# A change to a kernel

A Trainium2 kernel in Tile. Each change is traced through the code before it is run; then its result is given, and at the end why.

## The inputs

From the reference program:

~~~python
kernel_name = 'mk_adj_resnorm_d2_adj_256_068f74'
~~~

The reference program's inputs, by name, type and shape:

~~~text
x: float32 [2708, 256]
adj: float32 [2708, 2708]
L0_gnn_W1: float32 [64, 256]
L0_gnn_W2: float32 [64, 64]
L0_gnn_W3: float32 [64, 256]
L0_gnn_U1: float32 [2, 256, 256]
L0_gnn_U2: float32 [2, 256, 256]
L0_gnn_ln_g: float32 [256]
L0_gnn_ln_b: float32 [256]
L1_gnn_W: float32 [4, 256, 64]
L1_gnn_a: float32 [4, 128, 1]
~~~

## The kernel

This version passes the check below. Parts that the changes do not touch are left out, as marked.

~~~python
from contextlib import ExitStack
import concourse.bass as bass
import concourse.tile as tile
from concourse import mybir
from concourse.masks import make_identity
from concourse._compat import with_exitstack
F32 = mybir.dt.float32
BF16 = mybir.dt.bfloat16
I32 = mybir.dt.int32
AF = mybir.ActivationFunctionType
ALU = mybir.AluOpType
AX = mybir.AxisListType
PSUM = bass.MemoryType.PSUM
P = 128
TOP_P = 0.9
LN_EPS = 1e-5
NEG_SLOPE = 0.2
CHUNK = 512
CHUNKS_0, SORTED_0 = 16, 56
CHUNKS_1, SORTED_1 = 28, 48
SEGS = 7
GUESS = (-15.51493, 1.904322, -0.01908268)
STEP = (0.8376, 6.606, 0.9177, 3.68, 3.28)
JUMP = (0.665, 13.0, 0.2)
NARROW = 26.0
SPEND_BETWEEN, SPEND_1 = 7, (7, 6, 7, 7, 6, 7)
HELD, WAITING = 6, 4
LN2 = 0.6931471805599453
Z_LOW, Z_HIGH = 1e-25, 1e30
# ... lines 30 to 46 left out
):
    nc = tc.nc
    N, D = x.shape
    DA = w1T.shape[1]
    STEPS = u1T.shape[0]
    H, _, FO = gat_w.shape
    DC = D // P
    NT = (N + P - 1) // P
# ... lines 55 to 58 left out
    HT = NT // 2
    groups = []
    for t in range(NT):
        if groups and len(groups[-1]) < 4 and rows[groups[-1][0]] == rows[t]:
            groups[-1].append(t)
        else:
            groups.append([t])
    assert STEPS == 2 and DC == 2 and DA == 64 and H * FO == D
    const = ctx.enter_context(tc.tile_pool(name="const", bufs=1))
    small = ctx.enter_context(tc.tile_pool(name="small", bufs=4))
    def by_tile(dst, src, nt0=0, nt1=NT):
        t = nt0
        while t < nt1:
            u = t
            while u < nt1 and rows[u] == rows[t]:
                u += 1
            nc.sync.dma_start(
                dst[: rows[t], t - nt0 : u - nt0, :],
                src[off[t] : off[u]].rearrange("(t p) d -> p t d", p=rows[t]),
            )
            t = u
    xe = const.tile([P, NT, D + 1], F32, name="xe")
    nc.gpsimd.memset(xe[:, :, D : D + 1], 1.0)
    wx = const.tile([P, DC, D + 2 * H], F32, name="wx")
    ident = const.tile([P, P], F32, name="ident")
    make_identity(nc, ident)
    minus_half = const.tile([P, 1], F32, name="minus_half")
    nc.gpsimd.memset(minus_half, -0.5)
    sb, tj, s_src = (const.tile([P, NT, H], F32, name=k) for k in ("sb", "tj", "s_src"))
    kept = ctx.enter_context(tc.tile_pool(name="kept", bufs=1, space=bass.MemoryType.DRAM))
    vd = [kept.tile([P, D], F32, name=f"v_{t}") for t in range(NT)]
    bad = const.tile([1, 1], I32, name="bad")
    g_sb = const.tile([P, D], F32, name="g_sb")
    b_sb = const.tile([P, D], F32, name="b_sb")
    LATE = 4
    x_late = const.tile([P, LATE, D], F32, name="x_late")
    engines = {nc.tensor.engine, nc.scalar.engine, nc.vector.engine, nc.gpsimd.engine}
    def load_x(dst):
        step = 4
        for t0 in range(0, NT, step):
            by_tile(dst[:, t0:, 0:D], x, t0, min(t0 + step, NT))
    def layernorm(dst, src, m):
        st = small.tile([P, 6], F32, name="ln_st")
        nc.vector.bn_stats(st[:m], src)
        mv = small.tile([P, 2], F32, name="ln_mv")
        nc.vector.bn_aggr(mv[:m], st[:m])
        ve = small.tile([P, 1], F32, name="ln_ve")
        nc.vector.tensor_scalar(ve[:m], mv[:m, 1:2], LN_EPS, None, op0=ALU.add)
        rs = small.tile([P, 1], F32, name="ln_rs")
        nc.gpsimd.tensor_tensor(rs[:m], ve[:m], minus_half[:m], op=ALU.pow)
        yield
        nc.vector.tensor_scalar(
            dst, src, mv[:m, 0:1], rs[:m], op0=ALU.subtract, op1=ALU.mult
        )
    def sources(t, pool, room, queue=nc.sync):
        m = rows[t]
        tp = room()
        for c in range(DC):
            nc.tensor.transpose(tp[:, c, :m], xe[:m, t, c * P : (c + 1) * P], ident[:m, :m])
        xT = pool.tile([P, DC, P], F32, name="xT")
        nc.scalar.copy(xT[:, :, :m], tp[:, 0:DC, :m])
        yield
        wp = room().rearrange("p a b -> p (a b)")
        for c in range(DC):
            nc.tensor.matmul(
                wp[:m, : D + 2 * H], xT[:, c, :m], wx[:, c, :],
                start=(c == 0), stop=(c == DC - 1),
            )
        nc.scalar.activation(sb[:m, t, :], wp[:m, D : D + H], AF.Exp)
        nc.scalar.activation(tj[:m, t, :], wp[:m, D : D + H], AF.Exp, scale=NEG_SLOPE - 1.0)
        nc.scalar.copy(s_src[:m, t, :], wp[:m, D + H : D + 2 * H])
        vt = pool.tile([P, D], F32, name="cs")
        for h in range(H):
            cols = slice(h * FO, (h + 1) * FO)
            nc.scalar.activation(
                vt[:m, cols], wp[:m, cols], AF.Copy, scale=sb[:m, t, h : h + 1]
            )
        queue.dma_start(vd[t][:m], vt[:m])
    def norms(t, xt):
        m = rows[t]
        hh = xe[:m, t, 0:D]
        yield from layernorm(hh, hh, m)
        nc.gpsimd.tensor_mul(hh, hh, g_sb[:m])
        nc.gpsimd.tensor_add(hh, hh, xt[:m])
        yield
        yield from layernorm(hh, hh, m)
        yield
        if t < NT - LATE:
            yield
    GT = 8
    spans = [list(range(g, min(g + GT, NT))) for g in range(0, NT, GT)]
    GW = GT * rows[0]
    assert all(rows[t] == rows[span[0]] for span in spans for t in span)
    shared = [
        kept.tile([len(span) * H, rows[span[0]]], F32, name=f"shared{g}")
        for g, span in enumerate(spans)
    ]
    line = const.tile([GT * H, P], F32, name="line")
    def share(g, tr):
        span, m = spans[g], rows[spans[g][0]]
        k = len(span) * H
        nc.tensor.transpose(
            tr[:k, 0, :m],
            s_src[:m, span[0] : span[-1] + 1, :].rearrange("p t h -> p (t h)"), ident[:m, :m],
        )
        nc.scalar.activation(line[:k, :m], tr[:k, 0, :m], AF.Exp, scale=1.0 - NEG_SLOPE)
        nc.sync.dma_start(shared[g], line[:k, :m])
    def spread(g, r):
        lines = shared[g].rearrange("(t h) m -> h t m", h=H)
        n = len(spans[g]) * rows[spans[g][0]]
        for k in range(2):
            for h in range(2):
                nc.sync.dma_start(
                    r[k][:, h, :n].rearrange("p (t m) -> p t m", t=len(spans[g])),
                    lines[2 * k + h].partition_broadcast(P),
                )
    def room(pool):
        return [
            pool.tile([P, N], F32, name="e")[:, : 2 * GW].rearrange("p (h i) -> p h i", h=2)
            for _ in range(2)
        ]
    def turned(e, m, n, pool, ps, copy):
        grp = groups[n]
        tr = ps.tile([P, 4, P], F32, name="tr")
        for q, t in enumerate(grp):
            nc.tensor.transpose(
                tr[: rows[t], q, :m], e[:m, off[t] : off[t + 1]], ident[:m, :m]
            )
        eT = pool.tile([P, 4, P], F32, name="eT")
        k = rows[grp[0]]
        copy(eT[:k, : len(grp), :m], tr[:k, : len(grp), :m])
        return eT
    def weigh(acc, ahead, m, value, turn_next, between=None):
        for n, grp in enumerate(groups):
            eT, ahead = ahead, turn_next(n + 1)
            for q, t in enumerate(grp):
                nc.tensor.matmul(
                    acc, eT[: rows[t], q, :m], value(t),
                    start=(t == 0), stop=(t == NT - 1),
                )
            if between:
                between(n)
        return ahead
    def general_layer0():
        with ExitStack() as l0:
            rowp = l0.enter_context(tc.tile_pool(name="rowp", bufs=2))
            w0 = l0.enter_context(tc.tile_pool(name="w0", bufs=1))
            w1_sb = w0.tile([P, DC, DA], F32, name="w1_sb")
            w3_sb = w0.tile([P, DC, DA], F32, name="w3_sb")
            w2_sb = w0.tile([P, DA], F32, name="w2_sb")
            u_sb = w0.tile([P, STEPS, 2, DC, D], F32, name="u_sb")
# ... lines 210 to 217 left out
            NB = 24
            halves = w0.tile([P, NB], F32, name="halves")
            for k in range(NB):
                nc.gpsimd.memset(halves[:, k : k + 1], 2.0 ** (-k))
            keep = l0.enter_context(tc.tile_pool(name="keep", bufs=1))
            ep = l0.enter_context(tc.tile_pool(name="ep", bufs=2))
            wk = l0.enter_context(tc.tile_pool(name="wk", bufs=1))
            tpp = l0.enter_context(tc.tile_pool(name="tpp", bufs=4))
            adjp = l0.enter_context(tc.tile_pool(name="adjp", bufs=2))
            ps_lg = l0.enter_context(tc.tile_pool(name="ps_lg", bufs=2, space=PSUM))
            ps_tr = l0.enter_context(tc.tile_pool(name="ps_tr", bufs=2, space=PSUM))
            ps_ac = l0.enter_context(tc.tile_pool(name="ps_ac", bufs=2, space=PSUM))
            ps_sm = l0.enter_context(tc.tile_pool(name="ps_sm", bufs=2, space=PSUM))
            qT = keep.tile([P, N], F32, name="qT")
            kT = keep.tile([P, N], F32, name="kT")
            xf1 = keep.tile([P, NT, D], F32, name="xf1")
            xa1 = keep.tile([P, NT, D], F32, name="xa1")
            rinv = keep.tile([P, NT], F32, name="rinv")
            def project(s, t, src):
                m = rows[t]
                lo, hi = s * DA, (s + 1) * DA
                tp = ps_sm.tile([P, DC, P], F32, name="sm")
                for c in range(DC):
                    nc.tensor.transpose(tp[:, c, :m], src[:m, c * P : (c + 1) * P], ident[:m, :m])
                xT = rowp.tile([P, DC, P], F32, name="xT")
                nc.scalar.copy(xT[:, :, :m], tp[:, :, :m])
                pj = ps_sm.tile([P, 3, P], F32, name="sm")
# ... lines 245 to 250 left out
                h1 = rowp.tile([P, P], F32, name="h1")
                nc.scalar.copy(h1[lo:hi, :m], pj[lo:hi, 0, :m])
                nc.scalar.copy(kT[lo:hi, off[t] : off[t + 1]], pj[lo:hi, 1, :m])
                nc.tensor.matmul(
                    pj[lo:hi, 2, :m], w2_sb[lo:hi, :], h1[lo:hi, :m], start=True, stop=True
                )
                nc.scalar.copy(qT[lo:hi, off[t] : off[t + 1]], pj[lo:hi, 2, :m])
            def scores(s, t):
                m = rows[t]
                lo, hi = s * DA, (s + 1) * DA
                e = ep.tile([P, N], F32, name="e")
                for c0, w in chunks:
                    lg = ps_lg.tile([P, CHUNK], F32, name="lg")
                    nc.tensor.matmul(
                        lg[:m, :w], qT[lo:hi, off[t] : off[t + 1]], kT[lo:hi, c0 : c0 + w],
                        start=True, stop=True,
                    )
                    nc.scalar.copy(e[:m, c0 : c0 + w], lg[:m, :w])
                nmx = small.tile([P, 1], F32, name="nmx")
                nc.vector.tensor_reduce(nmx[:m], e[:m], axis=AX.X, op=ALU.max, negate=True)
                z = small.tile([P, 1], F32, name="z")
                nc.scalar.activation(e[:m], e[:m], AF.Exp, bias=nmx[:m], accum_out=z[:m])
                tau = small.tile([P, 1], F32, name="tau")
                nc.vector.tensor_scalar(tau[:m], z[:m], TOP_P, None, op0=ALU.mult)
                return e, tau
            def top_p(t, e, tau):
                m = rows[t]
                cand = small.tile([P, 1], F32, name="cand")
                mass = small.tile([P, 1], F32, name="mass")
                hit = small.tile([P, 1], F32, name="hit")
                nc.vector.memset(cand, 2.0 ** (-15 + 8))
                def evaluate():
                    scr = wk.tile([P, N], F32, name="scr")
                    nc.vector.scalar_tensor_tensor(
                        scr[:m], e[:m], cand[:m], e[:m],
                        op0=ALU.is_ge, op1=ALU.mult, accum_out=mass[:m],
                    )
                jumps = [8, 4, 2, 1]
                for k, j in enumerate(jumps):
                    evaluate()
                    nxt = jumps[k + 1] if k + 1 < len(jumps) else 0
                    up, down = 2.0 ** nxt, 2.0 ** (nxt - j)
                    nc.vector.tensor_scalar(
                        hit[:m], mass[:m], tau[:m], up - down, op0=ALU.is_ge, op1=ALU.mult
                    )
                    nc.vector.scalar_tensor_tensor(
                        cand[:m], hit[:m], down, cand[:m], op0=ALU.add, op1=ALU.mult
                    )
                bits = small.tile([P, NB], F32, name="bits")
                nc.vector.tensor_scalar(bits[:m], halves[:m], cand[:m], None, op0=ALU.mult)
                nc.vector.tensor_add(cand[:m], cand[:m], bits[:m, 1:2])
                for k in range(1, NB):
# ... lines 303 to 308 left out
                    nc.vector.scalar_tensor_tensor(
                        cand[:m], hit[:m], bits[:m, low : low + 1], cand[:m],
                        op0=ALU.subtract, op1=ALU.add,
                    )
                theta = cand
                nc.vector.scalar_tensor_tensor(
                    e[:m], e[:m], theta[:m], e[:m],
                    op0=ALU.is_ge, op1=ALU.mult, accum_out=mass[:m],
                )
                same = wk.tile([P, N], BF16, name="same")
                n_same = small.tile([P, 1], F32, name="n_same")
                nc.vector.tensor_scalar(
                    same[:m], e[:m], theta[:m], None,
                    op0=ALU.is_equal, op1=ALU.add, accum_out=n_same[:m],
                )
                ntheta = small.tile([P, 1], F32, name="ntheta")
                nc.vector.tensor_scalar(ntheta[:m], theta[:m], -1.0, None, op0=ALU.mult)
                rth = small.tile([P, 1], F32, name="rth")
                nc.vector.reciprocal(rth[:m], theta[:m])
                above = small.tile([P, 1], F32, name="above")
                nc.vector.scalar_tensor_tensor(
                    above[:m], n_same[:m], ntheta[:m], mass[:m], op0=ALU.mult, op1=ALU.add
                )
                need = small.tile([P, 1], F32, name="need")
                nc.vector.tensor_sub(need[:m], tau[:m], above[:m])
                nc.vector.tensor_mul(need[:m], need[:m], rth[:m])
                nc.vector.tensor_scalar(need[:m], need[:m], 0.5, 1.0, op0=ALU.max, op1=ALU.add)
                count = wk.tile([P, N], F32, name="scr")
                nc.vector.tensor_tensor_scan(
                    count[:m], same[:m], same[:m], 0.0, op0=ALU.add, op1=ALU.max
                )
                nc.vector.scalar_tensor_tensor(
                    same[:m], count[:m], need[:m], same[:m], op0=ALU.is_ge, op1=ALU.mult
                )
                nc.vector.scalar_tensor_tensor(
                    e[:m], same[:m], ntheta[:m], e[:m],
                    op0=ALU.mult, op1=ALU.add, accum_out=mass[:m],
                )
                rden = small.tile([P, 1], F32, name="rden")
                nc.vector.reciprocal(rden[:m], mass[:m])
                return rden
            def attend(t, e, rden, cur, dst):
                m = rows[t]
                ac = ps_ac.tile([P, CHUNK], F32, name="ac")
                def turn_next(n):
                    return turned(e, m, n, tpp, ps_tr, nc.scalar.copy) if n < len(groups) else None
                weigh(ac[:m, :D], turn_next(0), m, lambda j: cur[: rows[j], j, 0:D], turn_next)
                nc.scalar.activation(dst, ac[:m, :D], AF.Copy, scale=rden[:m])
            def walk(s, t, dst):
                m = rows[t]
                blk = adjp.tile([P, NT, P], F32, name="blk")
                by_tile(blk[:, :, :m], adjT[:, off[t] : off[t + 1]])
                cur, w = (xe, D + 1) if s == 0 else (xf1, D)
                ac = ps_ac.tile([P, CHUNK], F32, name="ac")
                for j in range(NT):
# ... lines 364 to 368 left out
                if s == 0:
                    rsum = small.tile([P, 1], F32, name="rsum")
                    nc.vector.tensor_scalar(rsum[:m], ac[:m, D : D + 1], 1.0, None, op0=ALU.add)
                    nc.vector.reciprocal(r, rsum[:m])
                own = rowp.tile([P, D], F32, name="own")
                nc.vector.tensor_add(own[:m], ac[:m, :D], cur[:m, t, 0:D])
                nc.vector.tensor_scalar(dst, own[:m], r, None, op0=ALU.mult)
            def finish(t, xf2, xa2):
                m = rows[t]
                terms = (xf1[:m, t, :], xa1[:m, t, :], xf2[:m], xa2[:m])
                yT = rowp.tile([P, STEPS * 2 * DC, P], F32, name="yT")
                for n in range(STEPS):
                    tp = ps_sm.tile([P, 2 * DC, P], F32, name="sm")
# ... lines 382 to 388 left out
                zp = ps_ac.tile([P, CHUNK], F32, name="ac")
                us = u_sb.rearrange("p s k c e -> p (s k c) e")
                for n in range(STEPS * 2 * DC):
# ... lines 392 to 394 left out
                    )
                xt = xe[:m, t, 0:D]
                hh = rowp.tile([P, D], F32, name="hh")
                nc.vector.tensor_add(hh[:m], zp[:m, :D], xt)
                list(layernorm(hh[:m], hh[:m], m))
                nc.vector.tensor_mul(hh[:m], hh[:m], g_sb[:m])
                nc.vector.tensor_add(hh[:m], hh[:m], b_sb[:m])
                nc.vector.tensor_add(hh[:m], hh[:m], xt)
                list(layernorm(xt, hh[:m], m))
            for t in range(NT):
                project(0, t, xe[:, t, 0:D])
            for s in range(STEPS):
                cur = xe if s == 0 else xa1
                ahead = scores(s, 0)
                for t in range(NT):
# ... lines 410 to 415 left out
                    else:
                        xf = rowp.tile([P, D], F32, name="xf2")
                        xa = rowp.tile([P, D], F32, name="xa2")
# ... lines 419 to 421 left out
                    if s == 0:
                        project(1, t, xa)
                    else:
                        finish(t, xf, xa)
            for t in range(NT):
                for _ in sources(t, rowp, lambda: ps_tr.tile([P, 4, P], F32, name="tr")):
                    pass
    def fast_layer0(ep, adjp):
        l0 = ExitStack()
        heldp, finp, rowp, w0, keep, tpp, sortp, keepb, wk = (
            l0.enter_context(tc.tile_pool(name=name, bufs=bufs))
# ... lines 433 to 437 left out
        ps_lg, ps_wk, ps_at, ps_tr = (
            l0.enter_context(tc.tile_pool(name=name, bufs=bufs, space=PSUM))
            for name, bufs in (("ps_lg", 2), ("ps_wk", 1), ("ps_at", 1), ("ps_tr", 2))
        )
        HN = N // 2
# ... lines 443 to 446 left out
        u_sb = w0.tile([P, 2, DC, STEPS, D], F32, name="u_sb")
        wkqk = w0.tile([P, DC, 3, DA], F32, name="wkqk")
        tmp = heldp.tile([P, D], F32, name="xa1")
        w1_raw = tmp[:, 0:P].rearrange("p (c e) -> p c e", c=DC)
        w2_sb = tmp[:DA, P : P + DA]
        w1_sb = heldp.tile([P, D], F32, name="xa1")[:DA].rearrange("p (c d) -> p c d", c=DC)
# ... lines 453 to 456 left out
        xm = keep.tile([P, NT, D], F32, name="xm")
        load_x(xm)
        for s in range(STEPS):
            for k, u in enumerate((u1T, u2T)):
                nc.sync.dma_start(u_sb[:, k, :, s], u[s].rearrange("(c p) e -> p c e", p=P))
        nc.sync.dma_start(g_sb, ln_g.partition_broadcast(P))
        nc.sync.dma_start(b_sb, ln_b.partition_broadcast(P))
        def constant(name, value, width=1, pool=w0):
            c = pool.tile([P, width], F32, name=name)
            nc.gpsimd.memset(c, value)
            return c
# ... lines 468 to 472 left out
        place = w0.tile([P, 8], F32, name="place")
# ... lines 474 to 482 left out
        wants = const.tile([P, NT, SEGS], F32, name="wants")
        haves = const.tile([P, NT, SEGS], F32, name="haves")
        nc.gpsimd.memset(wants, 0.0)
        nc.gpsimd.memset(haves, 0.0)
        ba = keepb.tile([P, NT, D], F32, name="ba")
        qT = keep.tile([P, N], F32, name="qT")
        dram = l0.enter_context(tc.tile_pool(name="dram", bufs=1, space=bass.MemoryType.DRAM))
        c1 = [dram.tile([P, D], F32, name=f"c1_{t}") for t in range(NT)]
        c2 = [dram.tile([P, D], F32, name=f"c2_{t}") for t in range(NT)]
        c3 = {t: dram.tile([P, D], F32, name=f"c3_{t}") for t in range(NT - WAITING)}
        kT = [wk.tile([P, HN], F32, name="junk"), keep.tile([P, HN], F32, name="kT1")]
        rinv = keep.tile([P, NT], F32, name="rinv")
        def query_weights():
            tr = ps_tr.tile([P, 4, P], F32, name="tr")
            for c in range(DC):
                nc.tensor.transpose(tr[:DA, c, :], w1_raw[:, c, :], ident)
            nc.vector.tensor_copy(w1_sb, tr[:DA, 0:DC, :])
            for c in range(DC):
                tr = ps_tr.tile([P, 4, P], F32, name="tr")
                nc.tensor.matmul(
                    tr[:, 0, :DA], w1_sb[:, c, :], w2_sb, start=True, stop=True
                )
                nc.vector.tensor_copy(wkqk[:, c, 1], tr[:, 0, :DA])
# ... lines 506 to 519 left out
        def turn(src, m, tp, copy, xT=None):
            if xT is None:
                xT = rowp.tile([P, DC, P], F32, name="xT")
            for c in range(DC):
                nc.tensor.transpose(
                    tp[:, c, :m], src[:m, c * P : (c + 1) * P], ident[:m, :m]
                )
            copy(xT[:, :, :m], tp[:, 0:DC, :m])
            return xT
        def scores(s, t):
            m = rows[t]
            cols = slice(off[t], off[t + 1])
            e = ep.tile([P, N], F32, name="e")
            halves = e.rearrange("p (h n) -> p h n", h=2)
            zp = small.tile([P, 3], F32, name="zp")
            for n, (c0, w) in enumerate(pieces):
                lg = ps_lg.tile([P, 2, CHUNK], F32, name="lg")
# ... lines 537 to 554 left out
        def new(name, m):
            return small.tile([P, 1], F32, name=name)[:m]
        def tally(t, e, rth, func, name):
            m = rows[t]
            acc = new(name, m)
            junk = wk.tile([P, HN], F32, name="junk").bitcast(BF16)
            nc.scalar.activation(
                junk[:m], e[:m], func, scale=rth, bias=minus1[:m], accum_out=acc
            )
            return acc
# ... lines 565 to 596 left out
        def bound(t, e, z, tau, rth, sign, over):
# ... lines 598 to 614 left out
            scr = wk.tile([P, N], F32, name="scr")
# ... lines 616 to 621 left out
        def candidates(s, t, src):
            m = rows[t]
            size = -(-N // parts[s])
            cand = sortp.tile([P, CHUNKS_1, 8], F32, name="cand")[:m, : parts[s]]
            for n in range(parts[s]):
                if n == parts[s] // 2:
                    yield
                nc.vector.max(cand[:, n, :], src[:m, n * size : min(N, (n + 1) * size)])
            return cand
        def settle(s, t, e, cand, tau):
# ... lines 632 to 636 left out
            work = sortp.tile([P, CHUNKS_1 * 8], F32, name="work")[:m, : parts[s] * 8]
            top = sortp.tile([P, SORTED_0], F32, name="top")[:m, :want]
# ... lines 639 to 642 left out
            sums = sortp.tile([P, SORTED_0], F32, name="sums")[:m, :want]
# ... lines 644 to 654 left out
            if s:
                yield
                need = new("need", m)
                upto = small.tile([P, SEGS], F32, name="upto")[:m]
# ... lines 659 to 670 left out
                nc.vector.tensor_sub(upto, haves[:m, t], upto)
                nc.vector.tensor_scalar(wants[:m, t], upto, need, None, op0=ALU.add)
                few = sortp.tile([P, SEGS, 8], F32, name="few")[:m]
                none = sortp.tile([P, SEGS, 8], F32, name="none")[:m]
# ... lines 675 to 677 left out
                )
                nc.vector.tensor_scalar(none, few, -1.0, None, op0=ALU.add)
                nc.vector.scalar_tensor_tensor(
                    few, few, nxt, none, op0=ALU.mult, op1=ALU.add
                )
                yield
                key = wk.tile([P, N], F32, name="scr")
# ... lines 685 to 687 left out
            yield
            den, rden = new("den", m), new("rden", m)
            nc.vector.scalar_tensor_tensor(
                e[:m], key[:m], nxt, e[:m], op0=ALU.is_gt, op1=ALU.mult, accum_out=den
            )
            nc.vector.reciprocal(rden, den)
            return rden
        def search(s, t):
            e, z, tau = yield from scores(s, t)
            if s:
                seen = yield from survey(t, e, z, tau)
                src, rest = bound(t, e, z, tau, *seen)
            else:
                src, rest = e, tau
            yield
            cand = yield from candidates(s, t, src)
            yield
            ready[t] = e, (yield from settle(s, t, e, cand, rest))
        def walks():
            queue = [
# ... lines 708 to 710 left out
            def load(s, t, j0, j1):
                m = rows[t]
                blk = adjp.tile([P, NT - HT, P], F32, name="blk")
                if (s, t) < (0, 2):
                    nc.gpsimd.memset(blk[:, :, 0:1], 0.0)
                by_tile(blk[:, :, :m], adjT[:, off[t] : off[t + 1]], j0, j1)
                return blk
            blocks = [load(*queue[0]), load(*queue[1])]
            yield
            for n, (s, t, j0, j1) in enumerate(queue):
                m = rows[t]
                cur, w = (xe, D + 1) if s == 0 else (xm, D)
                while s and unfinished:
                    yield True
                blk = blocks.pop(0)
                if n + 2 < len(queue):
                    blocks.append(load(*queue[n + 2]))
                if j0 == 0:
                    ac = ps_wk.tile([P, CHUNK], F32, name="walk")
                    if s and t >= NT - LATE:
                        ca = x_late[:, t - NT + LATE, :]
                        nc.gpsimd.memset(ca[:, 0:1], 0.0)
                    else:
                        ca = finp.tile([P, D], F32, name="ca", bufs=4)
                    if s:
                        cb = finp.tile([P, D], F32, name="cb")
                        nc.sync.dma_start(ca[:m], x[off[t] : off[t + 1], :])
                        nc.sync.dma_start(cb[:m], c2[t][:m])
                        if t in c3:
                            assert t in stored
                            held[t] = finp.tile([P, D], F32, name="cc")
                            nc.sync.dma_start(held[t][:m], c3[t][:m])
                    else:
                        nc.sync.dma_start(ca[:m], c1[t][:m])
                for j in range(j0, j1):
# ... lines 746 to 749 left out
                    if j == NT - 1:
                        doing.append(after_walk0(t, ac, ca) if s == 0 else finish(t, ac, ca, cb))
                        next(doing[-1])
                    yield j == NT - 1
        def after_walk0(t, ac, ca):
            m = rows[t]
            unfinished.add(t)
            r = rinv[:m, t : t + 1]
            xf = rowp.tile([P, D + 1], F32, name="xf")
            nc.vector.tensor_add(xf[:m], ac[:m, : D + 1], xe[:m, t, :])
            nc.vector.reciprocal(r, xf[:m, D : D + 1])
            yield
            nc.gpsimd.tensor_scalar(xf[:m, :D], xf[:m, :D], r, None, op0=ALU.mult)
            nc.gpsimd.tensor_add(xm[:m, t, :], xf[:m, :D], ca[:m])
            unfinished.remove(t)
        pair = []
        def after_attention0(t, xa):
            m = rows[t]
            yield
            if t % 2 == 0:
                pair[:] = [rowp.tile([P, DC, 2 * P], F32, name="xT2", bufs=1)]
            both = pair[0]
            xT = both[:, :, m * (t % 2) : m * (t % 2 + 1)]
            tp = ps_tr.tile([P, 4, P], F32, name="tr")
            turn(xa, m, tp, nc.scalar.copy, xT)
            yield
            if t % 2:
                pj = ps_tr.tile([P, 4, P], F32, name="tr").rearrange("p a b -> p (a b)")
# ... lines 778 to 780 left out
        def terms1(t, xT):
            m = rows[t]
            cy = ps_tr.tile([P, 4, P], F32, name="tr").rearrange("p a b -> p (a b)")
            for c in range(DC):
                nc.tensor.matmul(
                    cy[:m], xT[:, c, :], u_sb[:, 0, c].rearrange("p s e -> p (s e)"),
                    start=(c == 0), stop=(c == DC - 1),
                )
            cs = rowp.tile([P, D], F32, name="cs")
            nc.scalar.copy(cs[:m], cy[:m, 0:D])
            nc.scalar.copy(xe[:m, t, 0:D], cy[:m, D : 2 * D])
            nc.gpsimd.dma_start(c1[t][:m], cs[:m])
        def terms2(t, xT):
            m = rows[t]
            cy = ps_tr.tile([P, 4, P], F32, name="tr").rearrange("p a b -> p (a b)")
            for c in range(DC):
                nc.tensor.matmul(
                    cy[:m], xT[:, c, :m], u_sb[:, 1, c].rearrange("p s e -> p (s e)"),
                    start=(c == 0), stop=(c == DC - 1),
                )
            cs = rowp.tile([P, D], F32, name="cs")
            nc.scalar.copy(cs[:m], cy[:m, 0:D])
            nc.scalar.copy(ba[:m, t, :], cy[:m, D : 2 * D])
            nc.gpsimd.dma_start(c2[t][:m], cs[:m])
        def finish(t, ac, ca, cb):
            m = rows[t]
            xt = xe[:m, t, 0:D]
            xw = rowp.tile([P, D], F32, name="xw")[:m]
            nc.vector.tensor_add(xw, ac[:m, :D], xm[:m, t, :])
            yield
            nc.scalar.activation(xw, xw, AF.Copy, scale=rinv[:m, t : t + 1])
            while t not in held:
                yield
            nc.gpsimd.tensor_add(xt, ca[:m], cb[:m])
            nc.gpsimd.tensor_add(xt, xt, xw)
            nc.gpsimd.tensor_add(xt, xt, held.pop(t)[:m])
            nc.gpsimd.tensor_add(ca[:m], ca[:m], b_sb[:m])
            if t < NT - LATE:
                yield
                yield from norms(t, ca)
                yield from sources(t, rowp, lambda: ps_tr.tile([P, 4, P], F32, name="tr"))
        going, doing, unfinished, stored = [], [], set(), set()
        ready, held = {}, {}
        stream = walks()
        owed = [0]
        def advance(parts):
            for g in list(parts):
                if next(g, parts) is parts:
                    parts.remove(g)
        def slot(spend, begin=None):
            advance(going)
            if begin and begin[1] < NT:
                going.append(search(*begin))
                next(going[-1])
            advance(doing)
            owed[0] += spend
            while owed[0] > 0:
                owed[0] -= 1
                if next(stream, True):
                    break
        def step(s, cur, spend):
            first = None
            for t in range(NT):
                m = rows[t]
                e, rden = ready[t]
                ac = ps_at.tile([P, CHUNK], F32, name="att")
                if s == 0 and t == NT - 1:
                    next(stream)
                if s and t == NT - 2:
                    share(0, ps_tr.tile([P, 4, P], F32, name="tr"))
# ... lines 851 to 853 left out
                def between(n):
                    last = n == len(groups) - 1
                    if last:
                        xa = heldp.tile([P, D], F32, name="xa1")
                        nc.scalar.activation(xa[:m], ac[:m, :D], AF.Copy, scale=rden)
                        if s and t in c3:
                            nc.gpsimd.dma_start(c3[t][:m], xa[:m])
                            stored.add(t)
                        elif s:
                            held[t] = xa
                        else:
                            doing.append(after_attention0(t, xa))
                    slot(spend[n], (s, t + 3) if n == len(groups) - 2 else None)
                def turn_next(n):
                    u = t + n // len(groups)
                    if u == NT:
                        return None
                    return turned(ready[u][0], rows[u], n % len(groups), tpp, ps_tr, nc.scalar.copy)
                first = weigh(
                    ac[:m, :D], first or turn_next(0), m,
                    lambda j: cur[: rows[j], j, 0:D], turn_next, between,
                )
                ready.pop(t)
        def layer1_weights():
            tmp = wk.tile([P, N], F32, name="scr")
# ... lines 879 to 889 left out
            for c in range(DC):
                nc.gpsimd.tensor_copy(wx[:, c, 0:D], wg[:, c].rearrange("p h o -> p (h o)"))
                for k in range(2):
                    lo = FO * (1 - k)
                    nc.vector.tensor_mul(pr, wg[:, c], ga[:, :, lo : lo + FO])
                    nc.vector.tensor_reduce(
                        wx[:, c, D + k * H : D + (k + 1) * H], pr, axis=AX.X, op=ALU.add
                    )
        x_turned = ba.rearrange("p t d -> p (t d)")[:, : DC * N].rearrange(
            "p (c n) -> p c n", c=DC
        )
        def turn_x(grp):
            k = rows[grp[0]]
            w, c0 = k * len(grp), off[grp[0]]
            tp = ps_lg.tile([P, 2, CHUNK], F32, name="lg")
            for c in range(DC):
                for q, t in enumerate(grp):
# ... lines 907 to 909 left out
                    )
                copy = nc.vector.tensor_copy if c else nc.scalar.copy
                copy(x_turned[:, c, c0 : c0 + w], tp[:, c, :w])
            return c0, w
        with tc.manual_schedule(engines=engines):
            query_weights()
            ahead = turn_x(groups[0])
            for n in range(len(groups)):
# ... lines 918 to 920 left out
                pj = ps_tr.tile([P, 4, P], F32, name="tr").rearrange("p a b -> p (a b)")
# ... lines 922 to 926 left out
            for n in range(10):
                slot(0, (0, n // 4) if n in (0, 4, 9) else None)
                for t in range(n * NT // 10, (n + 1) * NT // 10):
                    terms1(t, x_turned[:, :, off[t] : off[t + 1]])
# ... lines 931 to 934 left out
            for t in range(3):
                for n in range(6):
                    slot(SPEND_BETWEEN, None if n else (1, t))
                    if (t, n) == (2, 2):
                        break
# ... lines 940 to 943 left out
        def verdict(room):
            good = small.tile([P, 2, NT], F32, name="good")
            for s, r in enumerate(sorted_):
                z, nxt, most, above, left = facts[s]
                ok, more = good[:, s, :], small.tile([P, NT], F32, name="more")
                nc.vector.tensor_tensor(ok, most, nxt, op=ALU.is_le)
                nc.vector.scalar_tensor_tensor(
                    ok, nxt, 0.0, ok, op0=ALU.is_gt, op1=ALU.mult
                )
                if s:
                    yield
                    nc.vector.tensor_tensor(wants, wants, haves, op=ALU.min)
                    nc.vector.tensor_reduce(more, wants, axis=AX.X, op=ALU.max)
                    nc.vector.scalar_tensor_tensor(
                        ok, more, 8.0, ok, op0=ALU.is_le, op1=ALU.mult
                    )
                    yield
                    nc.vector.tensor_tensor(more, most, nxt, op=ALU.is_equal)
                    nc.vector.tensor_add(above, above, left)
                    nc.vector.tensor_scalar(above, above, float(r), None, op0=ALU.is_lt)
                    nc.vector.tensor_mul(more, more, above)
                    nc.vector.scalar_tensor_tensor(
                        ok, more, 0.0, ok, op0=ALU.is_equal, op1=ALU.mult
                    )
                    yield
                    nc.vector.scalar_tensor_tensor(
                        ok, left, float(r), ok, op0=ALU.is_lt, op1=ALU.mult
                    )
                else:
                    nc.vector.tensor_add(more, above, left)
                    nc.vector.scalar_tensor_tensor(
                        ok, more, float(r), ok, op0=ALU.is_equal, op1=ALU.mult
                    )
                yield
                nc.vector.scalar_tensor_tensor(
                    ok, z, Z_LOW, ok, op0=ALU.is_gt, op1=ALU.mult
                )
                nc.vector.scalar_tensor_tensor(
                    ok, z, Z_HIGH, ok, op0=ALU.is_lt, op1=ALU.mult
                )
            total = small.tile([P, 1], F32, name="total")
            nc.vector.tensor_reduce(
                total, good.rearrange("p s t -> p (s t)"), axis=AX.X, op=ALU.add
            )
            yield
            pt = room()[0:1, 0, 0:1]
            nc.tensor.matmul(pt, total, ones, start=True, stop=True)
            yield
            nc.vector.tensor_scalar(
                bad, pt, -1.0, float(2 * NT * P), op0=ALU.mult, op1=ALU.add
            )
        l0.close()
        return ahead, verdict
    def layer1(ep, adjp, r=None, verdict=None):
        l1 = ExitStack()
        pp, pj, rp, keep = (
            l1.enter_context(tc.tile_pool(name=name, bufs=bufs))
            for name, bufs in (("pp", 2), ("pj", 1), ("rp", 1), ("keep1", 1))
        )
        DEEP = 3
        ps_u = l1.enter_context(tc.tile_pool(name="ps_u", bufs=2, space=PSUM))
        ps_v = l1.enter_context(tc.tile_pool(name="ps_v", bufs=1, space=PSUM))
        first = list(range(GT, NT - LATE)) + list(range(GT)) + list(range(NT - LATE, NT))
        v = {}
        for t in reversed(first):
            v[t] = keep.tile([P, H, FO], F32, name=f"v{t}")
        def aux():
            return ps_u.tile([P, H, P], F32, name="aux")
        def neighbours(g, j):
            k = rows[j]
            i0, i1 = off[spans[g][0]], off[spans[g][-1] + 1]
            bar = adjp.tile([P, NT - HT, P], F32, name="blk")
            bar = bar.rearrange("p t d -> p (t d)")[:k, : i1 - i0]
            nc.sync.dma_start(bar, adjT[off[j] : off[j + 1], i0:i1])
            nc.scalar.activation(bar, bar, AF.Sign)
            nc.scalar.activation(bar, bar, AF.Square)
            if j in spans[g]:
                own = bar[:, off[j] - i0 : off[j + 1] - i0]
                nc.vector.tensor_tensor(own, own, ident[:k, :k], op=ALU.max)
            return bar
        def settle(g, t, val, den, u, last):
            m = rows[t]
            cols = slice(off[t] - off[spans[g][0]], off[t + 1] - off[spans[g][0]])
            for q in range(2):
                nc.tensor.transpose(u[:m, q, :], val[:, q, cols], ident)
            nc.tensor.transpose(u[:m, 2, :], den[:, cols], ident)
            rden = small.tile([P, H], F32, name="rden")
            nc.vector.reciprocal(
                rden[:m], u[:m, 2, :].rearrange("p (h o) -> p h o", h=H)[:, :, 0]
            )
            res = pp.tile([P, H, FO], F32, name="res", bufs=3)
            sums = u[:m, 0:2, :].rearrange("p q (h o) -> p (q h) o", h=2)
            if last and t % 2:
                nc.vector.tensor_tensor(
                    res[:m], sums, rden[:m].unsqueeze(2).to_broadcast([m, H, FO]), op=ALU.mult
                )
            else:
                for h in range(H):
                    nc.scalar.activation(
                        res[:m, h, :], sums[:, h, :], AF.Copy, scale=rden[:m, h : h + 1]
                    )
            yield
            flat = res[:m].rearrange("p h o -> p (h o)")
            nc.gpsimd.tensor_add(flat, flat, xe[:m, t, 0:D])
            yield
            o = pp.tile([P, D], F32, name="o")[:m]
            yield from layernorm(o, flat, m)
            if last:
                nc.sync.dma_start(out[off[t] : off[t + 1], :], o)
                return
            yield
            nc.scalar.dma_start(out[off[t] : off[t + 1], :], o)
        if r is None:
            share(0, aux())
            r = room(ep)
            spread(0, r)
        order = [
            (g, n, j) for g in range(len(spans))
            for n, j in enumerate(range(NT) if g else first)
        ]
        cuts = []
        for span in spans:
            gw = off[span[-1] + 1] - off[span[0]]
            cuts.append([(c, min(CHUNK, gw - c)) for c in range(0, gw, CHUNK)])
        targets, masks, probs, acc = {0: r}, {}, {}, {}
        def mask(n):
            if n < len(order):
                g, _, j = order[n]
                if g == 0:
                    nc.sync.dma_start(
                        v[j][: rows[j]].rearrange("p h o -> p (h o)"), vd[j][: rows[j]]
                    )
                masks[n] = neighbours(g, j)
        def weights(n):
            if n < len(order):
                g, _, j = order[n]
                k, gw = rows[j], off[spans[g][-1] + 1] - off[spans[g][0]]
                probs[n] = [pj.tile([P, GW], F32, name=f"pt{h}_{n % DEEP}") for h in range(H)]
                bar = masks.pop(n)
                for h, pt in enumerate(probs[n]):
                    nc.vector.scalar_tensor_tensor(
                        pt[:k, :gw], targets[g][h // 2][:k, h % 2, :gw], tj[:k, j, h : h + 1],
                        bar, op0=ALU.max, op1=ALU.mult,
                    )
        def values(n, heads):
            g, at, j = order[n]
            k, at = rows[j], dict(start=(at == 0), stop=(at == NT - 1), skip_group_check=True)
            for c, (c0, w) in enumerate(cuts[g]):
                for h in heads:
                    q = h % 2
                    nc.tensor.matmul(
                        acc[h // 2][c][q * FO : (q + 1) * FO, :w],
                        v[j][:k, h, :], probs[n][h][:k, c0 : c0 + w], **at,
                    )
        def denominators(n):
            g, at, j = order[n]
            k, at = rows[j], dict(start=(at == 0), stop=(at == NT - 1), skip_group_check=True)
            for c, (c0, w) in enumerate(cuts[g]):
                for h in range(H):
                    nc.tensor.matmul(
                        acc[2][c][h * 32 : (h + 1) * 32, :w],
                        sb[:k, j, h : h + 1].to_broadcast([k, 32]),
                        probs[n][h][:k, c0 : c0 + w], **at,
                    )
            del probs[n]
        def prepared(t):
            yield from norms(t, x_late[:, t - NT + LATE, :])
            yield from sources(t, pp, aux, nc.scalar)
        late = [prepared(t) for t in range(NT - LATE, NT)] if verdict else []
        if verdict:
            late.append(verdict(aux))
        rest, running = [], []
        def beside(g, i):
            for part in late[:2]:
                if next(part, late) is late:
                    late.remove(part)
            for part in list(running):
                if next(part, running) is running:
                    running.remove(part)
            if rest and i >= 2 and i % 2 == 0:
                running.append(settle(*rest.pop(0)[:4], aux(), False))
                next(running[-1])
            if i == NT // 2 and g + 1 < len(spans):
                share(g + 1, aux())
                if g % 2:
                    targets[g + 1] = room(ep)
                else:
                    targets[g + 1] = [rp.tile([P, 2, GW], F32, name=f"r{q}") for q in range(2)]
                spread(g + 1, targets[g + 1])
# ... lines 1133 to 1136 left out
        for n in range(0, len(order), 2):
# ... lines 1138 to 1141 left out
            if i == 0:
                acc = [
                    [ps_v.tile([P, CHUNK], F32, name=f"acc{k}_{c}") for c in range(len(cuts[g]))]
# ... lines 1145 to 1147 left out
            if last:
                val = pp.tile([P, 2, GW], F32, name="val", bufs=1)
                den = pp.tile([P, GW], F32, name="den", bufs=1)
            for u in (n, n + 1):
                for k in range(2):
                    values(u, (2 * k, 2 * k + 1))
                    if last and u > n:
                        for c, (c0, w) in enumerate(cuts[g]):
                            copy = nc.scalar.copy if c == 0 else nc.vector.tensor_copy
                            copy(val[:, k, c0 : c0 + w], acc[k][c][:, :w])
            for u in (n, n + 1):
                denominators(u)
            if last:
                for c, (c0, w) in enumerate(cuts[g]):
                    copy = nc.scalar.copy if c == 0 else nc.vector.tensor_copy
                    copy(den[:, c0 : c0 + w], acc[2][c][:, :w])
                assert not rest
                rest = [(g, t, val, den) for t in spans[g]]
            else:
                beside(g, i + 1)
            weights(n + 3)
            mask(n + 4)
        assert not late
        homes = [ps_v.tile([P, CHUNK], F32, name=f"acc{k}_{c}") for k in range(2) for c in range(2)]
        while rest or running:
            for part in list(running):
                if next(part, running) is running:
                    running.remove(part)
            if rest:
                u = homes.pop(0).rearrange("p (h m) -> p h m", h=H) if homes else aux()
                running.append(settle(*rest.pop(0), u, True))
                next(running[-1])
        l1.close()
    with ExitStack() as both:
        adjp = both.enter_context(tc.tile_pool(name="adjp", bufs=3))
        ep = both.enter_context(tc.tile_pool(name="ep", bufs=3))
        left = fast_layer0(ep, adjp)
        with tc.manual_schedule(engines=engines):
            layer1(ep, adjp, *left)
    flag = nc.values_load(bad[0:1, 0:1])
    with tc.If(flag > 0):
        general_layer0()
        with ExitStack() as again:
            adjp = again.enter_context(tc.tile_pool(name="adjp", bufs=3))
            ep = again.enter_context(tc.tile_pool(name="ep", bufs=3))
            layer1(ep, adjp)
_ARGS = [
# ... lines 1195 to 1207 left out
_OUT = ((2708, 256), "float32")
def kernel(**inputs):
    import numpy as _np
    import concourse.bacc as _bacc
    import concourse.tile as _tile
    from concourse import mybir as _mybir
    from concourse.bass_utils import run_bass_kernel_spmd as _run
    nc = _bacc.Bacc("TRN2", target_bir_lowering=False, num_devices=1)
    arrays, args = {}, []
    for name, source, order in _ARGS:
        a = _np.asarray(inputs[source])
        a = _np.ascontiguousarray(a if order is None else a.transpose(order))
        arrays[f"in_{name}_dram"] = a
        args.append(
            nc.dram_tensor(
# ... lines 1223 to 1227 left out
    args.append(nc.dram_tensor("out_0_dram", shape, dt, kind="ExternalOutput").ap())
# ... lines 1229 to 1233 left out
~~~

## The check

Each version is built for the chip and then run in the instruction-level simulator with its race detector on. The run must end, and the outputs must be finite and agree with the reference within bounds. A version can fail by a data race, a semaphore race, a deadlock, NaN or inf, wrong values, a read of memory that it has not written, or a refusal by the build. The simulator fills memory that was never written with NaN and refuses most reads of bytes that still belong to an earlier tile. Tile gives a tile its slot at its first write; tiles of one tag take their slots in the order in which the code first writes them, while other ready work may be reordered; a deadlock over slots is found when the kernel is built.

## Change 1, to the kernel above

~~~diff
--- before.py
+++ after.py
@@ -110,6 +110,18 @@
         nc.vector.tensor_scalar(
             dst, src, mv[:m, 0:1], rs[:m], op0=ALU.subtract, op1=ALU.mult
         )
+    def layernorm_beside(dst, src, m):
+        col = {k: small.tile([P, 1], F32, name=f"lb_{k}")[:m] for k in ("nm", "sq", "rs", "nb")}
+        nm, sq, rs, nb = col.values()
+        nc.scalar.activation(dst, src, AF.Copy, accum_out=sq)
+        nc.gpsimd.tensor_scalar(nm, sq, -1.0 / D, None, op0=ALU.mult)
+        yield
+        nc.scalar.activation(dst, src, AF.Square, bias=nm, accum_out=sq)
+        nc.gpsimd.tensor_scalar(sq, sq, 1.0 / D, LN_EPS, op0=ALU.mult, op1=ALU.add)
+        nc.gpsimd.tensor_tensor(rs, sq, minus_half[:m], op=ALU.pow)
+        nc.gpsimd.tensor_mul(nb, nm, rs)
+        yield
+        nc.scalar.activation(dst, src, AF.Identity, scale=rs, bias=nb)
     def sources(t, pool, room, queue=nc.sync):
         m = rows[t]
         tp = room()
@@ -134,14 +146,15 @@
                 vt[:m, cols], wp[:m, cols], AF.Copy, scale=sb[:m, t, h : h + 1]
             )
         queue.dma_start(vd[t][:m], vt[:m])
-    def norms(t, xt):
+    def norms(t, xt, norm=layernorm, other=None):
         m = rows[t]
         hh = xe[:m, t, 0:D]
-        yield from layernorm(hh, hh, m)
-        nc.gpsimd.tensor_mul(hh, hh, g_sb[:m])
-        nc.gpsimd.tensor_add(hh, hh, xt[:m])
+        h2 = hh if other is None else other()[:m]
+        yield from norm(h2, hh, m)
+        nc.gpsimd.tensor_mul(h2, h2, g_sb[:m])
+        nc.gpsimd.tensor_add(h2, h2, xt[:m])
         yield
-        yield from layernorm(hh, hh, m)
+        yield from norm(hh, h2, m)
         yield
         if t < NT - LATE:
             yield
@@ -1047,10 +1060,20 @@
             nc.gpsimd.tensor_add(flat, flat, xe[:m, t, 0:D])
             yield
             o = pp.tile([P, D], F32, name="o")[:m]
-            yield from layernorm(o, flat, m)
             if last:
+                st = small.tile([P, 6], F32, name="ln_st")[:m]
+                mv = small.tile([P, 2], F32, name="ln_mv")[:m]
+                ve, rs, nb = (small.tile([P, 1], F32, name=f"ln_{k}")[:m] for k in ("ve", "rs", "nb"))
+                nc.vector.bn_stats(st, flat)
+                nc.vector.bn_aggr(mv, st)
+                nc.vector.tensor_scalar(ve, mv[:, 1:2], LN_EPS, None, op0=ALU.add)
+                nc.gpsimd.tensor_tensor(rs, ve, minus_half[:m], op=ALU.pow)
+                nc.gpsimd.tensor_scalar(nb, mv[:, 0:1], rs, -1.0, op0=ALU.mult, op1=ALU.mult)
+                yield
+                nc.scalar.activation(o, flat, AF.Identity, scale=rs, bias=nb)
                 nc.sync.dma_start(out[off[t] : off[t + 1], :], o)
                 return
+            yield from layernorm_beside(o, flat, m)
             yield
             nc.scalar.dma_start(out[off[t] : off[t + 1], :], o)
         if r is None:
@@ -1107,15 +1130,21 @@
                     )
             del probs[n]
         def prepared(t):
-            yield from norms(t, x_late[:, t - NT + LATE, :])
+            yield from norms(
+                t, x_late[:, t - NT + LATE, :], layernorm_beside,
+                lambda: pp.tile([P, D], F32, name="h2", bufs=4),
+            )
             yield from sources(t, pp, aux, nc.scalar)
-        late = [prepared(t) for t in range(NT - LATE, NT)] if verdict else []
+        late = []
         if verdict:
-            late.append(verdict(aux))
+            late += [[k, prepared(NT - LATE + k)] for k in range(LATE)]
+            late.append([LATE, verdict(aux)])
         rest, running = [], []
         def beside(g, i):
-            for part in late[:2]:
-                if next(part, late) is late:
+            for part in list(late):
+                if part[0] > 0:
+                    part[0] -= 1
+                elif next(part[1], late) is late:
                     late.remove(part)
             for part in list(running):
                 if next(part, running) is running:
@@ -1170,13 +1199,12 @@
         assert not late
         homes = [ps_v.tile([P, CHUNK], F32, name=f"acc{k}_{c}") for k in range(2) for c in range(2)]
         while rest or running:
-            for part in list(running):
-                if next(part, running) is running:
-                    running.remove(part)
+            new = []
             if rest:
                 u = homes.pop(0).rearrange("p (h m) -> p h m", h=H) if homes else aux()
-                running.append(settle(*rest.pop(0), u, True))
-                next(running[-1])
+                new = [settle(*rest.pop(0), u, True)]
+                next(new[0])
+            running = [p for p in running[::-1] if next(p, running) is not running][::-1] + new
         l1.close()
     with ExitStack() as both:
         adjp = both.enter_context(tc.tile_pool(name="adjp", bufs=3))
~~~

### Trace

1. The hunks, in order.
- Hunk 1 adds `layernorm_beside`: four `small` tags `lb_nm`, `lb_sq`, `lb_rs`, `lb_nb` ([P,1], 4 slots each), three ScalarE activations that write `dst`, four GpSimd ops.
- Hunk 2 gives `norms` the arguments `norm` and `other`; the first norm writes `h2`, the second writes `hh` back.
- Hunk 3 inlines the `last` norm of layer 1's `settle` (new tag `ln_nb`) and sends the other case to `layernorm_beside(o, flat, m)`.
- Hunk 4 makes `prepared` use `layernorm_beside` with tag `h2` in `pp` (`bufs=4`), and replaces the window `late[:2]` by start delays 0 to 4.
- Hunk 5 reorders the tail loop: the new `settle` starts first, and `running` advances newest first.

2. Arithmetic and aliasing of `layernorm_beside`. Copy accumulates the row sum into `sq`; `nm = -sum/D`. Square with `bias=nm` accumulates the sum of (x−mean)². `rs = (sq/D+eps)^-0.5`, `nb = nm*rs`, and Identity gives (x−mean)·rs. Does the scratch write to `dst` destroy `src`? The calls are `norm(h2, hh)`, `norm(hh, h2)` and `(o, flat)`, always two distinct tiles. `finish` keeps the defaults, so `h2 = hh` as before. Each `lb_*` tile is written before it is read. The second `accum_out=sq` must not add onto the first; the Trainium skill does not say how the accumulator is reset, but `sq` is read by GpSimd between the two, so Tile orders that pair. The inlined `last` form computes `nb = mean*rs*-1`, the same result.

3. Legality. All new GpSimd operands are SBUF fp32, so the ban on PSUM for that engine is kept. `flat` is the SBUF tile `res`. The Trainium skill ("ScalarE activation tables: per-element evaluation and per-set limits") allows per-partition pointers for scale and bias and an accumulator output with any table. It notes special operand handling for Copy; here Copy carries no pointer bias, and the biased calls use Identity and Square. Space: `h2` is 256×4 B×4 = 4 KiB per partition, plus five small tags. The SBUF total cannot be formed, since pool sizes are left out.

4. Segment counts of `prepared(t)` for t ≥ NT−LATE. Call a0: `h2` Copy, `sq`, `nm` (set A). a1: Square, `rs`, `nb`. a2: Identity, mul, add. a3: second norm, set B `sq`, `nm`. a4: B `rs`, `nb`. a5: Identity into `hh`. a6: `tp = room()`, transposes, copy to `xT`. a7: `wp = room()`, matmuls, store, end. Entry k waits k calls of `beside`, so it runs segment j at call k+j. The last ends at call 3+7 = 10.

5. Slots of `lb_*` (4 each). `lb_sq` A lives a0–a1, `lb_nm` likewise. Writes: call 0 A0, 1 A1, 2 A2, 3 B0 then A3, 4 B1, 5 B2, 6 B3. The fifth `sq` in write order is A3, needing a slot from A0, freed at call 1. The tile() calls all stand at the start of each norm; the first writes of `rs`/`nb` come one call later in the same relative order (call 4: B0 then A3), and each lives two calls. At most four live: fits. `h2` has one slot per late tile. `lb_*` use by `settle` begins only when `rest` fills after group 0, when `late` is done.

6. Slots of `aux` (`ps_u`, 2 slots) and `xT` (`pp`, 2 slots). Call 6: tp0, released after its copy in the same call. Call 7: wp0, tp1. Call 8: wp1, tp2. Call 9: wp2, tp3. Call 10: wp3. Each of these `aux` tiles has all its readers in its own call, so their rotation never waits on later code. `xT0` is written at 6 and read at 7; `xT2` is written at 8, after that read. `verdict(aux)` starts at call 4. Segments: s=0 up to its `yield` (call 4); z tests of s=0 and start of s=1 (5); 6; 7; 8; z tests and `total` (9); `pt = room()` and matmul (10); read of `pt` (11). `pt` holds a slot from call 10 to 11; wp3 holds the other in call 10 only. No cycle.

7. Does the work finish before its first reader? NT = 22 (2708 rows), GT = 8, `first` = 8..17, 0..7, 18..21. The late tiles 18..21 sit at order positions 18..21. The loop steps n by 2, with `beside(g, i + 1)` once per step except when `last`, then `weights(n + 3)` and `mask(n + 4)`. The lines that may hold further calls (1133–1147 of `layer1`) are left out. On the printed lines, call c occurs at n = 2c, and group 0 gives 10 calls (n = 0..18; n = 20 is `last`).

8. The reader `mask(n + 4)` loads `v[j]` from `vd[j]` for g = 0. `mask(18)` is traced at n = 14, after call 7; `prepared(18)` stores `vd[18]` at call 7: in time. Only even positions come from the printed `mask(n + 4)`, and only odd ones from `weights(n + 3)`, so the hidden lines hold the other `mask` and `weights` calls. `mask(20)` is traced at n = 16, after call 8. `prepared(20)` stores `vd[20]` at call 2+7 = 9. On this count the load is traced before the store.

9. Test of that count against the passing code. There a late tile took: layernorm yield (a0), yield (a1), layernorm yield (a2), yield (a3), `sources` yield (a4), end (a5): 6 calls. With `late[:2]`, tiles 18 and 19 end at call 5, tiles 20 and 21 at call 11. With one call per step, call 11 would fall after group 0, and the passing code would read `vd[20]` unwritten. It passes, so the count in step 7 is too low: the hidden lines call `beside` again, as `i + 1` suggests, and `if i == NT // 2` (11) and `i % 2 == 0` both need to be reachable, which demands odd and even i. With two calls per step, call 11 falls at n = 10. Whatever the hidden placement, the new finishing calls are 7, 8, 9, 10 against the old 5, 5, 11, 11. Tile 18 ends at n = 6, well ahead of its `mask` near n = 14. The suspicion of step 8 is withdrawn. `share(1, aux())` at i = 11 meets `pt`, whose read precedes it in that same call. `share(1)` reads `s_src` of tiles 8..15 only. `verdict` ends at call 11, so `assert not late` holds.

10. Non-last `settle`: starts every second call, one extra segment. `res` (3 slots) is written at s0, last read at s4 (Identity): starts at c, c+2, c+4 overlap at most three, and `running` advances before the new start. `o` (2 slots) is now first written at s2 (Copy), last read at s5 (store): o of c lives c+2..c+5, the third begins at c+6. Fits. Eight settles start at i = 2..16; the last ends at call 21 of its group, but `beside` is skipped at i = 21, so it may carry over to the next group or the tail, which is harmless for its own tiles.

11. Tail: `last` settle has s0 (`res`), s1 (add), s2 (stats), s3 (Identity into `o`, store). One starts per trip, and the new s0 is traced before the others advance. `next(new[0])` at trip k writes res_k. res_{k−3} has its last read, s3, at trip k, traced after the new s0. `res` has `bufs=3`, so at trip 3 res_0, res_1, res_2 are live and res_3 needs a fourth slot. Before, `running` advanced first, so res_0's last read came ahead of res_3's write. The last span has 22−16 = 6 tiles, so trip 3 occurs: t = 19, odd, written on VectorE; res_0's Identity is on ScalarE and can still run, needing only earlier stats. Trip 4: t = 20, even, writes res_4 with `nc.scalar.activation`, needing res_1's slot; res_1's Identity is on ScalarE, traced later in trip 4. This `layer1` runs inside `tc.manual_schedule(engines=engines)`, and ScalarE's queue is strict FIFO (the Trainium skill, "PSUM — Partial Sum Buffer"). The write of res_4 waits for a slot; res_2 and res_3 free later still, also by ScalarE Identity. The releasing instruction stands behind the waiting one.

12. Weighing. Arithmetic, operands and the staggered start close. The tail reorder leaves a slot cycle on `res` at t = 20, provided the manual schedule keeps traced order per engine. An SBUF overflow from `h2` is possible but unproven. Forecast: a deadlock found at build.

Verdict before the run: it deadlocks (chance of passing: 22 in 100).

### Result

The version deadlocked.

~~~text
DeadlockException: Deadlock detected!
Tile res_13322 (needed by I-13323, InstActivation from kernel.py::1055) is waiting for a slot of tag 'res' (without tag= or offset=, a tile's tag is its name) of pool 'pp' (bufs=3); all of that tag's slots are held by res_13270, res_13278, res_13300.
If the tiles on a line above must be live at the same time, raise bufs= for their tag or give some of them another tag.
  line 1257, in kernel: with _tile.TileContext(nc) as tc:
~~~

## Trying a fix

Step 11 holds: `res_13322` is the tail's t = 20 tile, whose first write is the Activation I-13323. Holders `res_13270`, `res_13278` and `res_13300` belong to t = 17, 18 and 19. The Identity that frees t = 17 stands later in ScalarE's order. That releasing step must come first.

~~~diff
--- before.py
+++ after.py
@@ -1202,4 +1202,6 @@
             new = []
             if rest:
+                if len(running) == 3:
+                    next(running.pop(0), None)
                 u = homes.pop(0).rearrange("p (h m) -> p h m", h=H) if homes else aux()
                 new = [settle(*rest.pop(0), u, True)]
~~~

With three settles running, the oldest has only its Identity and store left. Tracing these before the new start leaves two `res` tiles live, so the third slot is free for t = 19, 20 and 21. No SBUF is added, whereas `bufs=4` would cost 1 KiB per partition. A leftover settle of the previous span should end by trip 1. The remaining risk is a later fault, in values, that the deadlock hid. Chance of passing: 86 in 100.

The patched version passed the check.

The pass confirms that tracing the oldest settle's Identity and store before the new start closes the `res` cycle; the patched version was not run on a chip. The patch cures the fault for the check. It gives up part of the reorder: at three running settles the new one no longer starts first. `bufs=4` on `res` is another place to mend, untested. That a leftover settle ends by trip 1 was a guess at left-out lines.

## Why change 1 failed

A slot of `res` is free only after its tile's last read, and that read must not be traced behind the waiting write on the same engine. The slot rule comes from the message; the engine order from `tc.manual_schedule(engines=engines)`, and the deadlock shows that the Identity reads were not moved ahead. Before the change `running` advanced first, and the last read of `flat` was on VectorE, ahead of the new write.

On a chip. The build stops while the instructions are being ordered, so no program exists and nothing reaches a chip.

The trace in hindsight. Step 11 decided it, with the right tag, engine and slot count. Step 5 holds: the write order A0, A1, A2, B0, A3 and the bound of four live tiles both recount. The one-call count of step 7 was too low, as step 9 found from the passing code, and step 8's suspicion rested on it and was withdrawn; steps 7 to 10 rested on left-out lines of `layer1`. The patched version, which differs from the failing one only in the tail loop, settles SBUF space, the `accum_out` reuse and the late-tile timing for the check. The deadlock, not that pass, supports the traced order assumed under the manual schedule.

To carry over. When a change reorders generators that interleave under a manual schedule, or moves a tile's last reader to another engine, recount the live tiles of each tag against `bufs` and check whether the releasing read, or work that it needs, is traced behind the waiting write on the same engine.
